# A change to a kernel

A Trainium2 kernel in raw Bass. Each change is traced through the code before it is run; then its result is given, and at the end why.

## The reference

~~~python
import numpy as np
import jax
import jax.numpy as jnp
def _softmax(x, axis=-1):
    return jax.nn.softmax(x, axis=axis)
def _gelu(x):
    return jax.nn.gelu(x, approximate=True)
def _silu(x):
    return jax.nn.silu(x)
def _sigmoid(x):
    return jax.nn.sigmoid(x)
def _layernorm(x, axis=-1, eps=1e-05):
    m = jnp.mean(x, axis=axis, keepdims=True)
    v = jnp.var(x, axis=axis, keepdims=True)
    return (x - m) / jnp.sqrt(v + eps)
def _scatter_add(tgt, idx, src, axis=0):
    return tgt.at[idx].add(src)
def _segment_sum(src, seg, n):
    return jax.ops.segment_sum(src, seg, n)
kernel_name = 'mk_seq_postln_d1_jaxref_r8_7b13cb'
def setup_inputs(seed: int=0):
    np.random.seed(seed)
    _w = jnp.asarray
    def _L0_attn_setup():
        import jax, jax.numpy as jnp
        import numpy as np
        B, S, HID = (1, 256, 512)
        NH, NKV = (32, 8)
        HD = HID // NH
        GROUPS = NH // NKV
        ROPE_THETA = 10000.0
        def _rope_cos_sin(seq_len, head_dim, dtype=jnp.float32):
            inv_freq = 1.0 / ROPE_THETA ** (jnp.arange(0, head_dim, 2, dtype=jnp.float32) / head_dim)
            t = jnp.arange(seq_len, dtype=jnp.float32)
            freqs = jnp.outer(t, inv_freq)
            emb = jnp.concatenate([freqs, freqs], axis=-1)
            return (jnp.cos(emb).astype(dtype), jnp.sin(emb).astype(dtype))
        def _rotate_half(x):
            x1, x2 = jnp.split(x, 2, axis=-1)
            return jnp.concatenate([-x2, x1], axis=-1)
        def _apply_rope(x, cos, sin):
            return x * cos[None, None] + _rotate_half(x) * sin[None, None]
        key = jax.random.key(seed)
        k1, k2, k3, k4, k5 = jax.random.split(key, 5)
        return {'hidden_states': jax.random.normal(k1, (B, S, HID), jnp.float32), 'Wq': jax.random.normal(k2, (NH * HD, HID), jnp.float32) * 0.02, 'Wk': jax.random.normal(k3, (NKV * HD, HID), jnp.float32) * 0.02, 'Wv': jax.random.normal(k4, (NKV * HD, HID), jnp.float32) * 0.02, 'Wo': jax.random.normal(k5, (HID, NH * HD), jnp.float32) * 0.02}
    _L0_attn_in = _L0_attn_setup()
    def _L0_ffn_setup():
        import jax, jax.numpy as jnp
        import numpy as np
        HID, INTER = (512, 1792)
        B, S = (2, 256)
        def _binary_diff_weight(w, base):
            d = w - base
            coeff = jnp.mean(jnp.abs(d))
            return base + coeff * jnp.sign(d)
        key = jax.random.key(seed)
        ks = jax.random.split(key, 7)
        return {'hidden_states': jax.random.normal(ks[0], (B, S, HID), dtype=jnp.float32), 'w1': jax.random.normal(ks[1], (INTER, HID), dtype=jnp.float32) * 0.02, 'mean_w1': jax.random.normal(ks[2], (INTER, HID), dtype=jnp.float32) * 0.02, 'w2': jax.random.normal(ks[3], (HID, INTER), dtype=jnp.float32) * 0.02, 'mean_w2': jax.random.normal(ks[4], (HID, INTER), dtype=jnp.float32) * 0.02, 'w3': jax.random.normal(ks[5], (INTER, HID), dtype=jnp.float32) * 0.02, 'mean_w3': jax.random.normal(ks[6], (INTER, HID), dtype=jnp.float32) * 0.02}
    _L0_ffn_in = _L0_ffn_setup()
    _d = {'L0_attn_hidden_states': _L0_attn_in['hidden_states'], 'L0_attn_Wq': _L0_attn_in['Wq'], 'L0_attn_Wk': _L0_attn_in['Wk'], 'L0_attn_Wv': _L0_attn_in['Wv'], 'L0_attn_Wo': _L0_attn_in['Wo'], 'L0_ffn_w1': _L0_ffn_in['w1'], 'L0_ffn_mean_w1': _L0_ffn_in['mean_w1'], 'L0_ffn_w2': _L0_ffn_in['w2'], 'L0_ffn_mean_w2': _L0_ffn_in['mean_w2'], 'L0_ffn_w3': _L0_ffn_in['w3'], 'L0_ffn_mean_w3': _L0_ffn_in['mean_w3']}
    _x0 = _d['L0_attn_hidden_states']
    _d['L0_attn_hidden_states'] = jax.random.normal(jax.random.fold_in(jax.random.key(seed), 1), (4, 512, 512), dtype=_x0.dtype)
    del _x0
    return _d
def reference(L0_attn_hidden_states, L0_attn_Wq, L0_attn_Wk, L0_attn_Wv, L0_attn_Wo, L0_ffn_w1, L0_ffn_mean_w1, L0_ffn_w2, L0_ffn_mean_w2, L0_ffn_w3, L0_ffn_mean_w3):
    def _L0_attn_ref(hidden_states, Wq, Wk, Wv, Wo):
        import jax, jax.numpy as jnp
        import numpy as np
        B, S, HID = (1, 256, 512)
        NH, NKV = (32, 8)
        HD = HID // NH
        GROUPS = NH // NKV
        ROPE_THETA = 10000.0
        def _rope_cos_sin(seq_len, head_dim, dtype=jnp.float32):
            inv_freq = 1.0 / ROPE_THETA ** (jnp.arange(0, head_dim, 2, dtype=jnp.float32) / head_dim)
            t = jnp.arange(seq_len, dtype=jnp.float32)
            freqs = jnp.outer(t, inv_freq)
            emb = jnp.concatenate([freqs, freqs], axis=-1)
            return (jnp.cos(emb).astype(dtype), jnp.sin(emb).astype(dtype))
        def _rotate_half(x):
            x1, x2 = jnp.split(x, 2, axis=-1)
            return jnp.concatenate([-x2, x1], axis=-1)
        def _apply_rope(x, cos, sin):
            return x * cos[None, None] + _rotate_half(x) * sin[None, None]
        bsz, q_len, _ = hidden_states.shape
        q = (hidden_states @ Wq.T).reshape(bsz, q_len, NH, HD).transpose(0, 2, 1, 3)
        k = (hidden_states @ Wk.T).reshape(bsz, q_len, NKV, HD).transpose(0, 2, 1, 3)
        v = (hidden_states @ Wv.T).reshape(bsz, q_len, NKV, HD).transpose(0, 2, 1, 3)
        cos, sin = _rope_cos_sin(q_len, HD, hidden_states.dtype)
        q = _apply_rope(q, cos, sin)
        k = _apply_rope(k, cos, sin)
        k = jnp.repeat(k, GROUPS, axis=1)
        v = jnp.repeat(v, GROUPS, axis=1)
        scale = 1.0 / jnp.sqrt(jnp.asarray(HD, hidden_states.dtype))
        logits = jnp.einsum('bhqd,bhkd->bhqk', q, k) * scale
        causal = jnp.tril(jnp.ones((q_len, q_len), dtype=bool))
        logits = jnp.where(causal[None, None], logits, jnp.finfo(logits.dtype).min)
        attn = jax.nn.softmax(logits, axis=-1)
        out = jnp.einsum('bhqk,bhkd->bhqd', attn, v)
        out = out.transpose(0, 2, 1, 3).reshape(bsz, q_len, NH * HD)
        return out @ Wo.T
    def _L0_ffn_ref(hidden_states, w1, mean_w1, w2, mean_w2, w3, mean_w3):
        import jax, jax.numpy as jnp
        import numpy as np
        HID, INTER = (512, 1792)
        B, S = (2, 256)
        def _binary_diff_weight(w, base):
            d = w - base
            coeff = jnp.mean(jnp.abs(d))
            return base + coeff * jnp.sign(d)
        W1 = _binary_diff_weight(w1, mean_w1)
        W2 = _binary_diff_weight(w2, mean_w2)
        W3 = _binary_diff_weight(w3, mean_w3)
        gate = jnp.einsum('bsh,ih->bsi', hidden_states, W1)
        up = jnp.einsum('bsh,ih->bsi', hidden_states, W3)
        h = jax.nn.silu(gate) * up
        return jnp.einsum('bsi,hi->bsh', h, W2)
    x = L0_attn_hidden_states
    x = _layernorm(x + _L0_attn_ref(x, L0_attn_Wq, L0_attn_Wk, L0_attn_Wv, L0_attn_Wo), axis=-1)
    x = _layernorm(x + _L0_ffn_ref(x, L0_ffn_w1, L0_ffn_mean_w1, L0_ffn_w2, L0_ffn_mean_w2, L0_ffn_w3, L0_ffn_mean_w3), axis=-1)
    return x
_drawn_inputs = setup_inputs
def setup_inputs(seed=0):
    import zlib
    import numpy as np
    out = dict(_drawn_inputs(seed))
    spreads = {}
    factors = {'L0_attn_Wq': 8.0, 'L0_attn_Wk': 8.0}
    for name, (base, spread) in spreads.items():
        noise = np.random.default_rng([zlib.crc32(name.encode()), seed]).standard_normal(out[name].shape)
        drawn = base * np.exp(spread * noise) if base else spread * noise
        out[name] = jnp.asarray(drawn.astype(out[name].dtype))
    for name, factor in factors.items():
        out[name] = (out[name] * factor).astype(out[name].dtype)
    return out
~~~

## The kernel

This version passes the check below. Parts that the changes do not touch are left out, as marked.

~~~python
from contextlib import ExitStack
import numpy as np
import concourse.bass as bass
from concourse import mybir
F32 = mybir.dt.float32
F32R = mybir.dt.float32r
BF16 = mybir.dt.bfloat16
ALU = mybir.AluOpType
ACT = mybir.ActivationFunctionType
AX_X = mybir.AxisListType.X
P = 128
B, S, D = 4, 512, 512
NH, NKV, HD = 32, 8, 16
GH = NH // NKV
F = 1792
KT = D // P
QT = S // P
NT = F // P
SCALE = float(HD) ** -0.5
EPS = 1e-5
MASKED = -3.0e38
ROWS = 6 * HD
Q_PARTS = (0, 0, 1, 1, 0, 2)
K_PARTS = (0, 1, 0, 1, 2, 0)
U1 = [(0, 0, 4), (1, 0, 2), (1, 2, 2)] + [(t, h, 1) for t in (2, 3) for h in range(GH)]
U2 = [(t, h, 1) for t in (0, 1) for h in range(GH)] + [(2, 0, 2), (2, 2, 2), (3, 0, 4)]
NU = len(U1)
LAST2 = [max(n for n, u in enumerate(U2) if u[0] == t) for t in range(QT)]
LAG = 2
NCO = NT
V_TILE, K_TILE = 5, 4
PROJECT = {0: (V_TILE, "cur"), 1: (2, "cur"), 2: (3, "cur"), 4: (0, "nxt"), 5: (K_TILE, "nxt"), 6: (1, "nxt")}
PROJECT_AT = (3, 5, 7, 9)
# ... lines 34 to 39 stand in the diff
X_LOAD = (0, 6)
FIRST_CO = (6, 10)
ROPE_AT = (9, 10)
ADD_AT, STAT_AT, MAX_AT, DEN_AT = 1, 3, 3, 2
ADD_LAST, STAT_LAST, MAX_LAST = 4, 5, 5
MAX_TURN, MAX_TURN_LAST = 3, 4
TURN_AT, TURN_COPY = 9, 1
ROPE_LAST = 0
TURN = {1: 0, 3: 1}
ROPES = {1: 3, 2: 4, 4: 5, 5: 6, 6: 7}
SPLIT_X = {(2, 10): (0, 1), (4, 0): (2,), (4, 1): (3,)}
FIRST = ((K_TILE, 0), (0, 1), (1, 2))
N_ROPE = 5
OUT_STEP = 4
NORM_EARLY = (2, 4)
WEIGHT_LOAD, WEIGHT_DIFF = 4, 6
SIGN_AT = {(7, 2): 0, (7, 5): 1, (7, 8): 2}
WEIGHT_AT = {(0, 0): 0, (0, 4): 1, (1, 0): 2}
GATE_AT = (1, 2, 3, 5, 6, 7, 8, 9)
TURN_AT_B = ((3, 5, 7, 9), (2, 4, 6, 8), (2, 4, 6, 8))
VECTOR_TURNS = (1, 3, 4, 5, 6, 7, 9, 11)
def uses(prev, cur, nxt):
    have, order = {"prev": prev, "cur": cur, "nxt": nxt}, []
    for st in range(NKV):
        if st == NKV - 1 and prev:
            order.append(("out", st))
        if cur if st else prev:
            order.append(("max", st))
        if st in PROJECT and have[PROJECT[st][1]]:
            order.append(("project", st))
        if st in TURN and cur:
            order.append(("turn", st))
# ... lines 72 to 76 left out
class Section:
# ... lines 78 to 92 left out
    def behind(self, st, lag):
        g = st - lag
        if g >= 0:
            return (self.b * NKV + g, g) if self.cur else None
        return (self.b * NKV + g, g + NKV) if self.prev else None
    def tile(self, st, lag):
        g = self.behind(st, lag)
# ... lines 100 to 117 left out
def layer(nc, xt, x, wqkv, wo, wall, cos, sin, ident, identf, mask, out):
    with ExitStack() as top:
        def sem(name):
            return top.enter_context(nc.semaphore(name))
# ... lines 122 to 127 left out
        wq_high = sem("wq_high")
        xn_in = sem("xn_in")
        xn_late = sem("xn_late")
        ready0 = sem("ready0")
        wsplit = sem("wsplit")
        xt_in = [sem(f"xt_in{i}") for i in range(2)]
        xhigh = sem("xhigh")
        xsplit = sem("xsplit")
        g_done = sem("g_done")
        g_free = sem("g_free")
        added = sem("added")
        hi_out = sem("hi_out")
        rest = sem("rest")
        mid_out = sem("mid_out")
        lo_out = sem("lo_out")
        q_in = [[sem(f"q_in{i}_{part}") for part in range(3)] for i in range(4)]
        k_kept = [sem(f"k_kept{part}") for part in range(3)]
        k_in = [sem(f"k_in{i}") for i in range(2)]
        p1_done = sem("p1_done")
        p1_free = sem("p1_free")
        max_split = sem("max_split")
        max_part = sem("max_part")
# ... lines 150 to 155 stand in the diff
        den_in = sem("den_in")
        den_inv = sem("den_inv")
        inv_kept = sem("inv_kept")
        inv_in = sem("inv_in")
        o_norm = sem("o_norm")
        o_high = sem("o_high")
        o_split = sem("o_split")
        co_in = [sem(f"co_in{i}") for i in range(2)]
        co_diff = sem("co_diff")
        co_abs = sem("co_abs")
        var_out = sem("var_out")
        std_out = sem("std_out")
        shift_out = sem("shift_out")
        x1_out = sem("x1_out")
        chain = sem("chain")
        t_done = sem("t_done")
        t_high = sem("t_high")
        t_copied = sem("t_copied")
        t_out = sem("t_out")
        w_in = [sem(f"w_in{i}") for i in range(2)]
        w_diff = sem("w_diff")
        w_sign = sem("w_sign")
# ... lines 178 to 193 left out
        PS = top.enter_context(nc.psum_tensor("PS", [P, 8, 512], F32))
# ... lines 195 to 213 left out
        inv_dram = nc.dram_tensor("inv_dram", (KT, 2 * GH, S), F32, kind="Internal").ap()
        k_dram = nc.dram_tensor("k_dram", (3, HD, NKV, S), BF16, kind="Internal").ap()
        with ExitStack() as ctx:
            def sb(name, shape, dt):
                return ctx.enter_context(nc.sbuf_tensor(name, shape, dt))
            NC = NH * HD + 2 * NKV * HD
            NM = 3 * GH * QT
            woH, woL = sb("woH", [P, KT, D], F32R), sb("woL", [P, KT, D], F32R)
            idb, mkw = sb("idb", [P, P], BF16), sb("mkw", [P, S], BF16)
            mk = mkw[:, S - P:S]
            Oe = sb("Oe", [P, S], F32)
            Oc = sb("Oc", [P, KT, S], F32)
            den, inv = sb("den", [P, 2 * GH * S // P], F32), sb("inv", [P, 2 * GH * S // P], F32)
            Inv = sb("Inv", [P, S], F32)
            OH, OL = sb("OH", [P, KT, S], F32R), sb("OL", [P, KT, S], F32R)
            negM = sb("negM", [P, 2, GH, QT], F32)
            mp_all = sb("mp", [P, P], BF16)
            mp = mp_all[:, 0:NM].rearrange("p (a h t) -> p a h t", a=3, h=GH)
            mT = sb("mT", [NM, P], BF16)
            with ExitStack() as first:
# ... lines 234 to 236 left out
                xH, xL = sb1("xH", [P, KT, S], F32R), sb1("xL", [P, KT, S], F32R)
                xraw = sb1("xraw", [P, 2, S], F32)
                cs, sn = sb1("cs", [P, S], F32), sb1("sn", [P, S], F32)
                vT = sb1("vT", [P, S], F32)
                masked = sb1("masked", [P, 3, S], BF16)
                rp = sb1("rp", [P, 2, S], F32)
                parts = sb1("parts", [P, 3, S], BF16)
                Qs, Ks = sb1("Qs", [P, NH, S], BF16), sb1("Ks", [P, NKV, S], BF16)
                Pt_all = sb1("Pt", [P, GH * sum(S - P * t for t in range(QT))], F32)
                V = sb1("V", [P, QT, NKV, 2 * HD], F32)
# ... lines 247 to 252 left out
            XH, XL = sb("XH", [P, B, KT, S], F32R), sb("XL", [P, B, KT, S], F32R)
            weight_buffers(1)
            sg = sb("sg", [P, 2, S], F32)
            hH, hL = sb("hH", [P, 2, S], F32R), sb("hL", [P, 2, S], F32R)
            hb, hf = sb("hb", [P, S], F32), sb("hf", [P, S], F32)
            raw = Qs[:].rearrange("p h s -> p (h s)").bitcast(F32)
            Q0 = NH * S // 2 - KT * (NC + D)
            raw_q = raw[:, Q0:Q0 + KT * NC].rearrange("p (k n) -> p k n", k=KT)
            raw_o = Oc
            Pt, at_ = [], 0
            for t in range(QT):
                w = S - P * t
                Pt.append(Pt_all[:, at_:at_ + GH * w].rearrange("p (h w) -> p h w", h=GH))
                at_ += GH * w
            def first_x(k):
                return xraw[:, k] if k < 2 else rp[:, k - 2]
            def first_parts(n):
                return masked if n == 1 else parts
# ... lines 271 to 273 left out
            def part_free(eng, ps, b, part):
                tile, times = before(ps, b)
                if tile == K_TILE:
                    eng.wait_ge(k_kept[part], times * 16)
                else:
                    eng.wait_ge(q_in[tile][part], times * 16 * Q_PARTS.count(part))
            def g_bank(parity):
                return PS[:, BANK_G + parity, :]
            def sections(run):
                run.section(Section(0, False, True, True))
                for b in range(1, B - 1):
                    run.section(Section(b, True, True, True))
                run.section(Section(B - 1, True, True, False))
                run.section(Section(B, True, False, False))
            with nc.Block() as block:
                @block.sync
                def _(sp):
                    for k in range(KT):
                        sp.dma_start(first_x(k), xt[0, :, k, :]).then_inc(x0_in[k], 16)
                        sp.dma_start(raw_q[:, k], wqkv[:, k]).then_inc(wq_in[k], 16)
                    for dst, src in ((cs[:], cos), (sn[:], sin), (idb[:], ident), (mk, mask), (idf[:], identf)):
                        sp.dma_start(dst, src).then_inc(raw_in, 16)
                    sp.dma_start(raw_o[:], wo).then_inc(wo_in, 16)
                    def load(i, par):
                        for t in range(3):
                            sp.dma_start(Wr[par][:, t], wall[t, i]).then_inc(w_in[par], 16)
                    def load_xt(b, k):
                        hold(sp, xsplit, b * KT + k - 1, passed)
                        sp.dma_start(xraw[:, k % 2, :], xt[b, :, k, :]).then_inc(xt_in[k % 2], 16)
                    def stack_q(i, r, part, done):
                        hold(sp, done, r + 1, passed)
# ... lines 305 to 311 stand in the diff
                        sp.dma_start(k_dram[part], parts[:, part, :]).then_inc(k_kept[part], 16)
                    def stack_k(b, half):
                        for part in range(3):
# ... lines 315 to 328 stand in the diff
                                stack_k(b, 0)
                        else:
                            stack_q(tile, r, part, done)
                    def keep_inverse(t):
                        if t:
                            hold(sp, den_inv, t[0] + 1, passed)
                            sp.dma_start(inv_dram[t[1]], inv[:]).then_inc(inv_kept, 16)
                    def spread(t):
                        if t:
                            hold(sp, o_norm, t[0] + 1, passed)
                            hold(sp, inv_kept, t[0] * 16 + 16, passed)
                            sp.dma_start(Inv[:], inv_dram[t[1]].unsqueeze(1).broadcast_to([2 * GH, HD, S])
                                         ).then_inc(inv_in, 16)
                    def gather(g):
                        hold(sp, o_split, g[0] // 2 + 1, passed)
                        if g[0] == 0:
                            sp.wait_ge(wo_split, KT)
                        for h in range(GH):
                            row = HD * (GH * (g[1] % 2) + h)
                            sp.dma_start(Oc[row:row + HD, g[1] // 2, :], Oe[2 * HD * h:2 * HD * h + HD, :]).then_inc(o_kept, 16)
                    def section(sec):
                        b = sec.b
                        for st in range(NKV):
# ... lines 352 to 354 left out
                            if st == 2 and sec.cur and sec.prev:
                                hold(sp, p2_done, b * NKV * NU, passed)
# ... lines 357 to 365 left out
                            if mine and ps in (4, 5, 6):
                                last = {4: 1, 5: 3, 6: 3}[ps]
                                hold(sp, p2_done, (b * NKV + last + 1) * NU, passed)
                            if mine and ps in (1, 2) and sec.prev:
                                last = {1: 5, 2: 7}[ps]
                                hold(sp, p2_done, (b * NKV + last + 1 - NKV) * NU, passed)
# ... lines 372 to 374 left out
                            g = sec.behind(st, 3)
                            if g:
# ... lines 377 to 379 left out
                                half = 64 * (g[1] % 2)
                                sp.dma_start(den[half:half + 64, :], Oe[HD:P:2 * HD, :].rearrange("h (c x) -> h c x", x=den.shape[1])
# ... lines 382 to 395 left out
                    for tile, r in FIRST:
                        for part in range(3):
                            if r != 1 or part == 0:
                                stacks(tile, 0, r, part)
# ... lines 400 to 412 left out
                @block.gpsimd
                def _(pool):
# ... lines 415 to 418 left out
                            pool.tensor_tensor(w[:, 0], w[:, 0], w[:, 1], ALU.subtract).then_inc(w_diff, 1)
                    def split_max(g):
                        m = negM[:, g[1] % 2]
                        hold(pool, max_in, g[0] * 16 + 16, passed)
                        hold(pool, p1_free, g[0] * NU + NU + 2, passed)
                        pool.tensor_copy(mp[:, 0], m).then_inc(max_part, 1)
                        pool.wait_ge(max_part, g[0] * 3 + 1)
                        pool.tensor_tensor(m, m, mp[:, 0], ALU.subtract).then_inc(max_part, 1)
                        hold(pool, max_part, g[0] * 3 + 2, passed)
                        pool.tensor_copy(mp[:, 1], m).then_inc(max_part, 1)
                        pool.wait_ge(max_part, g[0] * 3 + 3)
                        pool.tensor_tensor(mp[:, 2], m, mp[:, 1], ALU.subtract).then_inc(max_split, 1)
                    def rope_add(r, n):
                        pool.wait_ge(g_free, n + 3)
                        pool.tensor_tensor(rp[:, 0], rp[:, 0], rp[:, 1], ALU.add).then_inc(added, 1)
                    def remainder(r):
                        pool.wait_ge(hi_out, r + 1)
                        pool.tensor_tensor(rp[:, 1], rp[:, 0], parts[:, 0], ALU.subtract).then_inc(rest, 1)
                    def low(r):
                        pool.wait_ge(mid_out, r + 1)
                        pool.tensor_tensor(parts[:, 2], rp[:, 1], parts[:, 1], ALU.subtract).then_inc(lo_out, 1)
                    def split_x(b, k):
# ... lines 441 to 446 stand in the diff
                        o = Oc[:, t[1], :]
                        pool.tensor_tensor(o, o, Inv[:], ALU.mult).then_inc(o_norm, 1)
                    def diff(b, c):
                        pool.wait_ge(co_in[c % 2], (b * (NCO // 2) + c // 2 + 1) * 16)
                        pool.tensor_tensor(co[:, c % 2, 0], co[:, c % 2, 0], co[:, c % 2, 1],
                                           ALU.subtract).then_inc(co_diff, 1)
                    def section(sec):
                        b = sec.b
                        for st in range(NKV):
                            ps = st - 1 if st else 7
                            mine = ps in ROPES and sec.has(PROJECT[ps][1])
                            r = ROPES.get(ps, 0) + b * N_ROPE
                            if sec.behind(st, 1):
                                split_max(sec.behind(st, 1))
                            if not sec.prev and st == 0:
                                for k in range(KT):
                                    pool.wait_ge(wo_high, k + 1)
                                    pool.tensor_tensor(woL[:, k], raw_o[:, k], woH[:, k].bitcast(F32), ALU.subtract
                                                       ).then_inc(wo_split, 1)
                            if sec.nxt and st in (3, 4):
                                split_x(b + 1, 2 * st - 6)
                                split_x(b + 1, 2 * st - 5)
                            if mine:
# ... lines 470 to 475 stand in the diff
                            if t and st in NORM_EARLY:
                                normalise(t)
# ... lines 478 to 483 stand in the diff
                                normalise(t)
                            t = split_tile(sec, st)
                            if t:
# ... lines 487 to 492 stand in the diff
                                weight_diff(0, 1)
                        if sec.prev:
                            pool.wait_ge(var_out, b)
                            pool.tensor_tensor(rs[:], sd[:], expo[:], ALU.pow).then_inc(std_out, 1)
                            pool.wait_ge(std_out, b)
                            pool.tensor_tensor(shift[:], mean[:], rs[:], ALU.mult).then_inc(shift_out, 1)
                    for k in range(KT):
                        split_x(0, k)
                    sections(Run(pool, section))
                    with pool.Fori(1, PAIRS) as it:
                        weight_diff(it, 0)
                        weight_diff(it, 1)
                    def low_h(i):
                        par = SHARED[i] % 2
                        pool.wait_ge(h_high, i + 1)
                        pool.tensor_tensor(hL[:, par], hf[:], hH[:, par].bitcast(F32), ALU.subtract).then_inc(h_out, 1)
                    low_h(0)
                    low_h(1)
                    for b in range(B):
                        pool.wait_ge(var2_out, b + 1)
                        pool.tensor_tensor(rs[:], sd[:], expo[:], ALU.pow).then_inc(std2_out, 1)
                        pool.wait_ge(std2_out, b + 1)
# ... lines 515 to 517 left out
                @block.scalar
                def _(act):
# ... lines 520 to 532 left out
                    def pair(it, first, last):
                        for u in range(UNITS):
                            i, b = u // B, u % B
                            if not (last and u == UNITS - 1) and not (first and u == 0):
                                sigmoid(it * UNITS + u + 1, (u + 1) % 2)
                            if last and it * UNITS + u + 1 in SHARED:
# ... lines 539 to 543 left out
                            if b < 3 and not (last and i == 1) and not (first and i == 0):
                                sign(it * 6 + 3 * i + 3, (i + 1) % 2, b)
                            if last and i == 1:
# ... lines 547 to 554 left out
                    def high(r, to=parts, ro=rp):
                        act.wait_ge(added, r + 1)
                        act.activation(to[:, 0], ro[:, 0], ACT.Copy).then_inc(hi_out, 1)
                    def middle(r, to=parts, ro=rp):
                        act.wait_ge(rest, r + 1)
                        act.activation(to[:, 1], ro[:, 1], ACT.Copy).then_inc(mid_out, 1)
                    def exp_unit(g, n):
                        t, h, m = U2[n]
                        w = S - P * t
                        act.wait_ge(p2_done, g[0] * NU + n + 1)
                        if h == 0 and t % 2 == 0:
                            act.wait_ge(pv_done, g[0] * 2 + t // 2 + 1)
                        act.activation(Pt[t][:, h:h + m, :],
                                       PS[:, BANKS_P2[(g[0] * NU + n) % 3], 0:m * w].rearrange("p (m w) -> p m w", m=m),
                                       ACT.Exp, scale=SCALE).then_inc(exped, 1)
# ... lines 570 to 585 left out
                    def section(sec):
                        b = sec.b
                        for st in range(NKV):
# ... lines 589 to 591 left out
                            g = sec.behind(st, LAG)
# ... lines 593 to 598 left out
                            for n in range(NU):
# ... lines 600 to 612 left out
                                if n == (MAX_SEND_LAST if st == NKV - 1 else MAX_SEND) and sec.use("max", st):
                                    act.wait_ge(g_free, sec.use("max", st)[0] + 3)
                                    h = GH * sec.behind(st, 1)[1]
                                    act.dma_start(Qs[ROWS:ROWS + 3, h:h + GH, :], mT[:]).then_inc(max_in, 16)
                                if n == O_COPY and sec.behind(st, 3):
                                    o_copy(sec.behind(st, 3))
# ... lines 619 to 632 left out
                                        act.wait_ge(o_norm, t[0] + 2)
                                        act.activation(OH[:, t[1]], Oc[:, t[1]], ACT.Copy).then_inc(o_high, 1)
                            if not sec.cur and st == 4:
                                for t in range(3):
                                    sign(3, 1, t)
                        if sec.prev:
                            act.wait_ge(shift_out, b)
                            for t in (0, 1):
                                yt = y[:, (b - 1) * QT + t, :]
                                act.activation(yt, yt, ACT.Identity, bias=shift[:, t:t + 1], scale=rs[:, t:t + 1]
                                               ).then_inc(x1_out, 1)
                    for k in range(KT):
                        act.wait_ge(x0_in[k], 16)
                        act.activation(xH[:, k], first_x(k), ACT.Copy).then_inc(xhigh, 1)
                        act.wait_ge(wq_in[k], 16)
                        act.activation(wqH[:, k], raw_q[:, k], ACT.Copy).then_inc(wq_high, 1)
                    for n, (tile, r) in enumerate(FIRST):
                        if n == 2:
                            act.wait_ge(k_in[0], 96)
                        high(r, first_parts(n), first_rope(n))
                        middle(r, first_parts(n), first_rope(n))
                        if n == 1:
                            for part, done in ((1, mid_out), (2, lo_out)):
# ... lines 656 to 662 stand in the diff
                    with act.Fori(1, PAIRS - 1) as it:
                        pair(it, False, False)
                    pair(PAIRS - 1, False, True)
                @block.vector
                def _(dve):
                    flinks = [0, 0]
                    def flink(ins):
                        ins.then_inc(fchain, 1)
                        flinks[1] += 1
                        return flinks[0] + flinks[1]
                    def weights(n3, par, t):
                        dve.wait_ge(w_sign, n3 + t + 1)
                        w = Wr[par][:, t]
                        a = flink(dve.scalar_tensor_tensor(out=w[:, 0], in0=w[:, 0], scalar=coef[:, t:t + 1],
                                                          in1=w[:, 1], op0=ALU.mult, op1=ALU.add))
                        dve.wait_ge(fchain, a)
                        a = flink(dve.tensor_copy(WH[par][:, t], w[:, 0]))
                        dve.wait_ge(fchain, a)
                        dve.tensor_tensor(WL[par][:, t], w[:, 0], WH[par][:, t].bitcast(F32),
                                          ALU.subtract).then_inc(w_out, 1)
                    def silu(n, par):
                        dve.wait_ge(sig_out, n + 1)
# ... lines 685 to 720 left out
                    def pair(it, first, last):
                        if not first:
                            flinks[:] = [(it - 1) * FCH_PAIR + FCH_START, 0]
                        for u in range(UNITS):
# ... lines 725 to 731 left out
                            if not (last and u == UNITS - 1) and not (first and u < 2):
# ... lines 733 to 738 left out
                            elif b < 3 and not (last and i == 1) and not (first and i == 0):
# ... lines 740 to 743 left out
                            if last and i == 1:
                                norm(n, b)
                        assert first or last or flinks[1] == FCH_PAIR
# ... lines 747 to 773 left out
                    def rope_products(r, use, i):
                        ps, half = g_bank(use[1]), P // 2
# ... lines 776 to 780 left out
                        elif i == 1:
                            dve.tensor_tensor(rp[0:half, 1], ps[half:P, :], sn[0:half, :], ALU.mult)
                        else:
                            dve.tensor_tensor(rp[half:P, 1], ps[0:half, :], sn[half:P, :], ALU.mult).then_inc(g_free, 1)
                    def maxima(g, n):
                        t, h, m = U1[n]
                        w = P * (t + 1)
                        dve.wait_ge(p1_done, g[0] * NU + n + 1)
                        for i in range(m):
                            bank = PS[:, BANKS_P1[(g[0] * NU + n) % 2], i * w:(i + 1) * w]
                            least = dve.tensor_tensor_reduce(masked[:, (g[0] * NU + n) % 2, i * w:(i + 1) * w], bank,
                                                             mkw[:, S - w:S], -1.0, -MASKED,
# ... lines 793 to 798 left out
                    def turn_copy(half, use):
                        dve.wait_ge(g_done, use[0] + 1)
                        dve.tensor_copy(V[:, :, 4 * half:4 * half + 4, 0:HD],
                                        g_bank(use[1])[:, 0:2 * P].rearrange("p (t h d) -> p t h d", t=QT, d=HD)
# ... lines 803 to 819 left out
                    def first_product(n, i):
                        ps, ro, half = g_bank(n % 2), first_rope(n), P // 2
# ... lines 822 to 826 left out
                        elif i == 1:
                            dve.tensor_tensor(ro[0:half, 1], ps[half:P, :], sn[0:half, :], ALU.mult)
                        else:
                            dve.tensor_tensor(ro[half:P, 1], ps[0:half, :], sn[half:P, :], ALU.mult).then_inc(g_free, 1)
# ... lines 831 to 834 left out
                    def first_rest(n):
                        ro, to = first_rope(n), first_parts(n)
                        dve.wait_ge(hi_out, n + 1)
                        dve.tensor_tensor(ro[:, 1], ro[:, 0], to[:, 0], ALU.subtract).then_inc(rest, 1)
                    def first_low(n):
                        ro, to = first_rope(n), first_parts(n)
# ... lines 841 to 859 left out
                    def section(sec):
# ... lines 861 to 866 left out
                        for st in range(NKV):
# ... lines 868 to 875 left out
                            for n in range(NU):
# ... lines 877 to 884 left out
                                at = {ADD_AT: (st - 1, 0), STAT_AT: (st - 1, 1)}
                                if st == NKV - 1:
                                    at[ADD_LAST], at[STAT_LAST] = (st, 0), (st, 1)
                                if n in at and sec.use("out", at[n][0]):
                                    of = at[n][0]
                                    (add_out, statistics)[at[n][1]](b - 1, of - OUT_STEP, sec.use("out", of))
                                    if not sec.cur and n == STAT_AT and of < OUT_STEP + 2:
                                        weights(3, 1, of - OUT_STEP)
                                if n == (MAX_LAST if st == NKV - 1 else MAX_AT) and sec.use("max", st):
                                    max_copy(sec.behind(st, 1), sec.use("max", st))
                                if n == DEN_AT and t:
# ... lines 896 to 919 left out
                    dve.memset(Ks[:], 1.0).then_inc(ready0, 1)
# ... lines 921 to 923 left out
                    dve.memset(mkw[:, 0:S - P], 0.0)
                    for ring in (g_free, pv_done, co_abs, h_out):
                        dve.sem_inc(ring, 2)
                    for ring, free in ((p1_free, 2), (exped, 3), (o_out, 1), (o_norm, 1), (o_kept, 64), (max_in, 16), (o_split, 4),
# ... lines 928 to 941 left out
                @block.tensor
                def _(pe):
# ... lines 944 to 977 left out
                    def pair(it, last):
                        for u in range(UNITS):
# ... lines 980 to 982 left out
                            elif not last:
# ... lines 984 to 995 left out
                    def turn_last(half):
                        if half == 0:
                            pe.wait_ge(h_out, 5)
                            pe.wait_ge(x1_out, B * QT)
                        for n in range((B - 1) * KT + 2 * half, (B - 1) * KT + 2 * half + 2):
                            if half:
# ... lines 1002 to 1014 left out
                    def begin_ffn():
                        pe.wait_ge(t_out, (B - 1) * KT)
                        pe.wait_ge(exped, B * NKV * NU + 3)
# ... lines 1018 to 1027 left out
                    def turn(half, use, v_use):
                        hold(pe, g_free, use[0] + 1, passed)
                        hold(pe, g_free, v_use + 3, passed)
                        rows = slice(64 * half, 64 * half + 64)
                        for t in range(QT):
                            m = pe.transpose(g_bank(use[1])[:, 64 * t:64 * (t + 1)], vT[rows, P * t:P * (t + 1)],
                                             idf[rows, rows])
                        m.then_inc(g_done, 1)
                    def pass1(g, n):
                        t, h0, m = U1[n]
                        w = P * (t + 1)
                        bank = PS[:, BANKS_P1[(g[0] * NU + n) % 2], :]
                        pe.wait_ge(p1_free, g[0] * NU + n + 1)
                        for i in range(m):
                            last = pe.matmul(bank[:, i * w:(i + 1) * w], Qs[0:ROWS, GH * g[1] + h0 + i, P * t:P * (t + 1)],
                                             Ks[0:ROWS, g[1], 0:w], start=True, stop=True)
                        last.then_inc(p1_done, 1)
                    def max_transpose(g, use):
                        pe.wait_ge(max_split, g[0] + 1)
                        pe.wait_ge(g_free, use[0] + 1)
                        pe.transpose(g_bank(use[1]).bitcast(BF16)[:, 0:P], mp_all[:], idb[:]).then_inc(g_done, 1)
                    def pass2(g, n):
                        t, h0, m = U2[n]
                        w = S - P * t
                        bank = PS[:, BANKS_P2[(g[0] * NU + n) % 3], :]
                        pe.wait_ge(exped, g[0] * NU + n + 1)
# ... lines 1054 to 1068 stand in the diff
                                                 tile_position=(0, 32 * h))
                        last.then_inc(pv_done, 1)
                    def project_out(b, t, use, k):
                        if k == 0:
                            pe.wait_ge(g_free, use[0] + 1)
                            if t == 0:
                                pe.wait_ge(wo_split, KT)
                        pe.wait_ge(o_split, b * KT + k + 5)
                        c = slice(P * t, P * (t + 1))
                        m = three(g_bank(use[1]), OH[:, k, c], OL[:, k, c], woH[:, k], woL[:, k], k, KT)
                        if k == KT - 1:
                            m.then_inc(g_done, 1)
                    def section(sec):
                        b = sec.b
                        for st in range(NKV):
                            if sec.cur:
                                if st % 2 == 0:
                                    for part in range(3):
                                        pe.wait_ge(q_in[st // 2][part], (b + 1) * 16 * Q_PARTS.count(part))
                                if st == 0:
                                    pe.wait_ge(k_in[0], (b + 1) * 96)
                                elif st == 4 and sec.prev:
                                    pe.wait_ge(k_in[1], b * 96)
                            g2, g3 = sec.behind(st, LAG), sec.behind(st, LAG + 1)
                            g1 = (b * NKV + st, st) if sec.cur else None
                            up, out_use = sec.use("project", st), sec.use("out", st)
                            for n in range(NU):
# ... lines 1096 to 1104 left out
                                if not sec.cur and (st, n) in TURN_X1:
                                    m = TURN_X1[st, n]
                                    if m == 0:
                                        pe.wait_ge(p1_free, B * NKV * NU + 2)
# ... lines 1109 to 1112 left out
                                if n == NU - 1 and sec.use("coef", st):
# ... lines 1114 to 1128 left out
                                if n == (MAX_TURN_LAST if st == NKV - 1 else MAX_TURN) and sec.use("max", st):
                                    max_transpose(sec.behind(st, 1), sec.use("max", st))
# ... lines 1131 to 1145 left out
def lay_out(a):
    x = a["L0_attn_hidden_states"]
    xt = x.transpose(0, 2, 1).reshape(B, KT, P, S).transpose(0, 2, 1, 3)
    xn = x.reshape(B, QT, P, D).transpose(0, 2, 1, 3)
    wq = a["L0_attn_Wq"].reshape(QT, 8, HD, D).transpose(0, 2, 1, 3).reshape(NH * HD, D)
    wk = a["L0_attn_Wk"].reshape(NKV, HD, D).transpose(1, 0, 2).reshape(NKV * HD, D)
# ... lines 1152 to 1161 left out
def constants():
    inv = (1.0 / 10000.0 ** (np.arange(0, HD, 2, dtype=np.float32) / HD)).astype(np.float32)
    ang = np.outer(np.arange(S, dtype=np.float32), inv).astype(np.float32)
# ... lines 1165 to 1171 left out
def kernel(**inputs):
# ... lines 1173 to 1181 left out
    return r.results[0]["out"].transpose(0, 2, 1, 3).reshape(B, S, D)
~~~

## The check

Each version is built for the chip and then run in the instruction-level simulator with its race detector on. The run must end, and the outputs must be finite and agree with the reference within bounds. A version can fail by a data race, a semaphore race, a deadlock, NaN or inf, wrong values, a read of memory that it has not written, or a refusal by the build. The simulator fills memory that was never written with NaN and refuses most reads of bytes that still belong to an earlier tile.

## Change 1, to the kernel above

~~~diff
--- before.py
+++ after.py
@@ -34,6 +34,7 @@
 OUT_AT = {5: (0,), 7: (1,), 10: (2, 3)}
 OUT_LAST = {2: (0, 1), 4: (2, 3)}
 PV_LATE, PV_EARLY = 1, 10
+POOL_MASKS = (0,)
 O_COPY, O_HIGH, R_HIGH, R_MID = 6, 7, 3, 7
 ABS_AT = (8, 10)
 CO_LOAD, MAX_SEND, MAX_SEND_LAST = (0, 9), 5, 7
@@ -150,6 +151,7 @@
         max_in = sem("max_in")
         p2_done = sem("p2_done")
         exped = sem("exped")
+        cut_out = [sem(f"cut_out{i}") for i in range(QT)]
         pv_done = sem("pv_done")
         o_out = sem("o_out")
         o_kept = sem("o_kept")
@@ -305,7 +307,7 @@
                         for n in range(6):
                             if Q_PARTS[n] == part:
                                 src = first_parts(r) if isinstance(r, int) and r < len(FIRST) else parts
-                                sp.dma_start(Qs[HD * n:HD * (n + 1), 8 * i:8 * i + 8, :],
+                                sp.dma_start(Qs[n:ROWS:6, 8 * i:8 * i + 8, :],
                                              src[:, part, :]).then_inc(q_in[i][part], 16)
                     def keep_k(r, part, done):
                         hold(sp, done, r + 1, passed)
@@ -315,14 +317,14 @@
                             hold(sp, k_kept[part], b * 16, passed)
                         h = slice(4 * half, 4 * half + 4)
                         for n in range(6):
-                            sp.dma_start(Ks[HD * n:HD * (n + 1), h, :], k_dram[K_PARTS[n], :, h, :]).then_inc(k_in[half], 16)
+                            sp.dma_start(Ks[n:ROWS:6, h, :], k_dram[K_PARTS[n], :, h, :]).then_inc(k_in[half], 16)
                     def stacks(tile, b, r, part):
                         done = (hi_out, mid_out, lo_out)[part]
                         if tile == K_TILE and isinstance(r, int) and r == 0:
                             sp.wait_ge(done, 1)
                             for n in range(6):
                                 if K_PARTS[n] == part:
-                                    sp.dma_start(Ks[HD * n:HD * (n + 1), :, :], parts[:, part, :]).then_inc(k_in[0], 16)
+                                    sp.dma_start(Ks[n:ROWS:6, :, :], parts[:, part, :]).then_inc(k_in[0], 16)
                         elif tile == K_TILE:
                             keep_k(r, part, done)
                             if part == 2:
@@ -441,6 +443,12 @@
                         pool.wait_ge(xhigh, b * KT + k + 1)
                         pool.tensor_tensor(xL[:, k], xraw[:, k % 2] if b else first_x(k), xH[:, k].bitcast(F32), ALU.subtract
                                            ).then_inc(xsplit, 1)
+                    def cut(g, t):
+                        if g and t in POOL_MASKS:
+                            pool.wait_ge(exped, g[0] * NU + LAST2[t] + 4)
+                            block = Pt[t][:, :, 0:P]
+                            pool.affine_select(block, block, [[0, GH], [1, P]], ALU.is_ge, 0.0, base=0,
+                                               channel_multiplier=-1).then_inc(cut_out[t], 1)
                     def normalise(t):
                         pool.wait_ge(o_kept, t[0] * 128 + 192)
                         pool.wait_ge(inv_in, t[0] * 16 + 16)
@@ -470,6 +478,7 @@
                                 rope_add(r, sec.use("project", ps)[0])
                             if mine:
                                 remainder(r)
+                            cut(sec.behind(st, LAG), 0)
                             if sec.nxt and st:
                                 diff(b, 2 * st - 2)
                             t = sec.tile(st, 5)
@@ -478,6 +487,7 @@
                             if mine:
                                 part_free(pool, ps, b, 2)
                                 low(r)
+                            cut(sec.behind(st, LAG), 1)
                             if sec.nxt and st:
                                 diff(b, 2 * st - 1)
                             if t and st not in NORM_EARLY:
@@ -487,6 +497,7 @@
                                 pool.wait_ge(o_high, t[0] + 1)
                                 pool.tensor_tensor(OL[:, t[1]], Oc[:, t[1]], OH[:, t[1]].bitcast(F32), ALU.subtract
                                                    ).then_inc(o_split, 1)
+                            cut(sec.behind(st, LAG), 2)
                             if sec.cur and not sec.nxt and st == WEIGHT_DIFF:
                                 weight_diff(0, 0)
                             if not sec.cur and st == 4:
@@ -656,7 +667,7 @@
                                 act.wait_ge(done, n + 1)
                                 for m in range(6):
                                     if Q_PARTS[m] == part:
-                                        act.dma_start(Qs[HD * m:HD * (m + 1), 0:8, :], first_parts(n)[:, part, :]
+                                        act.dma_start(Qs[m:ROWS:6, 0:8, :], first_parts(n)[:, part, :]
                                                       ).then_inc(q_in[0][part], 16)
                     sections(Run(act, section))
                     pair(0, True, False)
@@ -1054,15 +1065,18 @@
                         if n == 0:
                             pe.wait_ge(max_in, g[0] * 16 + 32)
                         for i in range(m):
-                            pe.matmul(bank[:, i * w:(i + 1) * w], Ks[0:ROWS + 3, g[1], P * t:P * (t + 1)],
-                                      Qs[0:ROWS + 3, GH * g[1] + h0 + i, P * t:S], start=True, stop=False)
-                            last = pe.matmul(bank[:, i * w:i * w + P], mk, idb[:], start=False, stop=True)
+                            last = pe.matmul(bank[:, i * w:(i + 1) * w], Ks[0:ROWS + 3, g[1], P * t:P * (t + 1)],
+                                      Qs[0:ROWS + 3, GH * g[1] + h0 + i, P * t:S], start=True, stop=t in POOL_MASKS)
+                            if t not in POOL_MASKS:
+                                last = pe.matmul(bank[:, i * w:i * w + P], mk, idb[:], start=False, stop=True)
                         last.then_inc(p2_done, 1)
                     def pv(g, pair):
                         if pair == 0:
                             pe.wait_ge(o_out, g[0] + 1)
                         pe.wait_ge(exped, g[0] * NU + LAST2[2 * pair + 1] + 4)
                         for t in (2 * pair, 2 * pair + 1):
+                            if t in POOL_MASKS:
+                                pe.wait_ge(cut_out[t], g[0] + 1)
                             for h in range(GH):
                                 last = pe.matmul(PS[32 * h:32 * (h + 1), BANK_O, P * t:S], V[:, t, g[1], :],
                                                  Pt[t][:, h, :], start=(t == 0), stop=(t == QT - 1),
~~~

### Trace

1. Hunks in order.
 - `POOL_MASKS = (0,)`: key tile 0 only.
 - `cut_out`: QT = 4 new semaphores.
 - `stack_q`, `stack_k`, the first-K branch of `stacks`, and the scalar queue's first-Q loop: destination rows `HD*n:HD*(n+1)` become `n:ROWS:6` in Qs or Ks.
 - `cut`: an in-place `affine_select` on `Pt[t][:, :, 0:P]`, incrementing `cut_out[t]`.
 - Three calls of `cut` in the Pool section, for t = 0, 1, 2.
 - `pass2`: the mask matmul is dropped for t = 0, and `stop` becomes true on the first matmul.
 - `pv`: waits on `cut_out[0]`.

2. Row permutation. ROWS = 96. For n = 0 the slice is 0, 6, ..., 90; for n = 5 it is 5, 11, ..., 95. Each has 16 rows, and the six are disjoint and cover 0..95. Row n + 6d of Qs holds dim d of part `Q_PARTS[n]`, and the same row of Ks holds dim d of `K_PARTS[n]`. Both matmuls contract over `0:ROWS` or `0:ROWS + 3`, so the products pair as before in another order. Is a writer still in the old layout? The printed writers are tile Q by sync, first Q by scalar, first K, and later K through `k_dram`; all four are changed. Rows 96..98, written by `mT[:]`, lie outside every slice. No old-layout writer is visible.

3. Shape and legality of those DMAs. The source `src[:, part, :]` has 128 partitions of 512, with partition = d*8 + h because `wq` is laid out (HD, 8). The destination is [16, 8, 512] in order d, h, s, so both run through 65536 elements alike. The partition step of 6 is in dim 0. The Trainium skill's DMA rules say the partition comes from dim 0 alone and warn against later dims that step partitions; here later dims stay within a row. Compute engines need a dim-0 step of one row, but none uses the stepped slice: the matmuls read `0:ROWS`. The K source `k_dram[K_PARTS[n], :, h, :]` is [16, 4, 512] against a [16, 4, 512] destination.

4. Ordering of those writes. Increment counts stay: Q part 0 appears 3 times, part 1 twice, part 2 once, and PE waits `16 * Q_PARTS.count(part)` for each part. K gets six increments, 96. PE waits for every part before reading, so which rows belong to which part is immaterial. Reuse is held by `p2_done`, which covers all rows of the reader. Two DMAs in flight write interleaved but distinct partitions, so no byte is shared.

5. The mask itself. `pass2` puts keys on output partitions and queries on the free dim, with block 0:P the diagonal. For t = 0, w = 512 and `Pt[0]` is [128, 4, 512]; `block` is [128, 4, 128]. The pattern `[[0, GH], [1, P]]` with multiplier -1 and base 0 gives q - p, kept when >= 0, else 0.0. That is key <= query on the diagonal too, for all four heads. Queries 128..511 see all of keys 0..127, so the rest needs no mask. The operand is SBUF fp32 on Pool, away from PSUM. The input and output patterns coincide element for element, so the in-place form reads each element before replacing it.

6. PSUM group. With t = 0, `start=True, stop=True` on one matmul is a complete group. `last` is set on every loop trip, so `last.then_inc(p2_done, 1)` stays defined. For t = 1..3 the mask matmul remains. Units of t = 0 have m = 1 and w = 512, one bank exactly.

7. Does Pool wait for all writers? LAST2[0] = 3. `exped` starts at 3 (`(exped, 3)`), and unit n of g brings it to g*11 + n + 4. For g = 0 the wait is 7, after units 0..3; for g = 15 it is 172, and 165 + 3 + 4 = 172; for g = 31, 341 + 7 = 348 likewise. Scalar instructions are the sole later increments, issued on a strict FIFO. The first pass2 needs `exped` >= 1, so the initial increment precedes any exp.

8. Does PV read after the cut, and does the next exp write after PV? PE waits `cut_out[0]` >= g + 1 and one cut per g gives exactly that, since `cut` is called once per step with t = 0 and the other two calls fall out on `t in POOL_MASKS`. The next group's unit 0 has h == 0, t % 2 == 0 and waits `pv_done` >= 2g + 1 for its own g. With a start of 2, the previous group's pair 0 reaches 2(g-1) + 3 = 2g + 1. Pool's write is therefore ordered before the overwrite by way of PE.

9. Can the new waits close a cycle? At step st Pool does `split_max`, in steps 3 and 4 also two `split_x` calls where the section has a next batch, then `rope_add`, `remainder`, then `cut` for g = st - 2. `exp_unit` 3 runs on scalar in the same step. Scalar's `high` is at slot 3 (R_HIGH) and needs `added`, issued before the cut; `middle` at slot 7 needs `rest`, also before it. `low`, `diff`, `normalise` and the OL split come after the cut; on scalar and PE the last three feed scalar slots 7 and later (O_HIGH = 7, ABS_AT 8 and 10), or PE out slots 5, 7, 10, while `low` feeds the sync queue and VectorE. PE's last-step slots 2 and 4 need `o_split` values from tiles normalised by step 4. PE's pass2 unit 3 thus needs nothing behind the cut. `pv` pair 0 at slot 10 (PV_EARLY) waits for the cut, whose needs are all in earlier slots. The exact slot order within the loops is left out, but the constants leave room.

10. Section edges. In section B, `behind(st, 2)` gives g = 30, 31 for st = 0, 1 and None afterwards; in section 0 it is None for st < 2. The `if g and` test skips None, and a tuple (0, 0) is truthy, so group 0 is not skipped. 32 cuts meet 32 waits. Pool's end-of-section `var_out` wait comes after the step-7 cut.

11. Magnitude of unmasked scores. The subtracted maximum is causal, so future keys can give exp a positive argument. Wq and Wk carry a factor 8: q and k have deviation about sqrt(512)*0.16 = 3.6, so scaled logits have deviation about 13. Query 0 sees only key 0; a gap above 88.7 to the best of 127 future keys would give inf. With 128 query-0 rows, typical gaps reach 50 to 80, and a gap beyond 88 has perhaps one chance in seven. Even then, `affine_select` selects 0.0 rather than multiplying, so inf never reaches PV. A finite large value vanishes the same way. The remaining question is whether an intermediate inf would be reported.

12. Weighing. No certain fault stands. The riskiest new access is Pool's in-place write to `Pt[0]` between exp and PV, closed by `pe.wait_ge(cut_out[t], g[0] + 1)` together with the `pv_done` wait in `exp_unit`. The residual risks are exp overflow before the cut, ranked first, and a strict treatment of interleaved partition writes. The forecast is a pass.

Verdict before the run: it passes the check (chance of passing: 77 in 100).

### Result

The version produced NaN or inf.

~~~text
NonfiniteError: dt.float32@PS_set+1024:[[4096, 128], [1, 512]]_acted has 110 nonfinite elements, 0.1678466796875%
~~~

## Trying a fix

Step 11 found this: exp overflows on future keys left unmasked. The `_acted` output came from `PS` offset 1024, bank 2, [128, 512]; 110 of its 65536 elements are nonfinite. The later cut cannot help; scores must be bounded before `ACT.Exp`, without the mask matmul.

~~~diff
--- before.py
+++ after.py
@@ -153,4 +153,5 @@
         exped = sem("exped")
         cut_out = [sem(f"cut_out{i}") for i in range(QT)]
+        clipped = sem("clipped")
         pv_done = sem("pv_done")
         o_out = sem("o_out")
@@ -576,7 +577,12 @@
                         if h == 0 and t % 2 == 0:
                             act.wait_ge(pv_done, g[0] * 2 + t // 2 + 1)
-                        act.activation(Pt[t][:, h:h + m, :],
-                                       PS[:, BANKS_P2[(g[0] * NU + n) % 3], 0:m * w].rearrange("p (m w) -> p m w", m=m),
-                                       ACT.Exp, scale=SCALE).then_inc(exped, 1)
+                        to = Pt[t][:, h:h + m, :]
+                        scores = PS[:, BANKS_P2[(g[0] * NU + n) % 3], 0:m * w].rearrange("p (m w) -> p m w", m=m)
+                        if t in POOL_MASKS:
+                            act.activation(to, scores, ACT.Relu, scale=-SCALE).then_inc(clipped, 1)
+                            act.wait_ge(clipped, g[0] * GH + h + 1)
+                            act.activation(to, to, ACT.Exp, scale=-1.0).then_inc(exped, 1)
+                        else:
+                            act.activation(to, scores, ACT.Exp, scale=SCALE).then_inc(exped, 1)
                     def o_copy(g):
                         act.wait_ge(pv_done, g[0] * 2 + 4)
~~~

For tile 0, exp(-relu(-SCALE * x)) never exceeds 1. Allowed scores are at most zero after the maximum is subtracted, up to rounding, so they keep their values; Pool still zeroes future keys. Four units per group give `clipped` g * 4 + h + 1. The first write to `Pt[0]` keeps the `pv_done` guard, and `exped` still follows both reads. The remaining risks are one more semaphore and a fault in the Pool select that the overflow hid. Chance of passing: 86 in 100.

The patched version passed the check.

The run confirms the bounded exp, the `clipped` count and the Pool select together; the patched version was not run on a chip. The patch cures the overflow: every tile 0 exponent is now at most zero. It keeps the Pool cut and the dropped mask matmul, and adds one scalar instruction and one wait per tile 0 unit. Bank release still waits for `exped`, though the Relu is now the bank's last reader.

## Why change 1 failed

The rule is that subtracting a maximum bounds the exp only for the scores that the maximum covers; any other score needs a bound of its own before the exp, such as a mask or a clamp. The maximum in `maxima` is taken with `mkw`, so it covers causal keys only. Before the change, the `mk`, `idb[:]` matmul made the other scores of the diagonal block hugely negative before `ACT.Exp`. A select after the exp removes the value but not the overflow, and the check fires at the exp.

On a chip the exp may also give inf, but this was not run: the page "ScalarE: Activation LUTs" of the Trainium skill gives +Inf for an input of +Inf, while the inputs here are finite. By the code, every such element lies in the part `affine_select` fills with 0.0 before `pv`, so the output is likely unharmed (not run).

The trace in hindsight. Step 11 found the mechanism and then misjudged it. It put overflow at "perhaps one chance in seven", leaned on "inf never reaches PV", and left open whether an intermediate inf would be reported. Two things went unchecked.

First, only query 0 was counted, in its 128 rows. Any early query has a maximum over few keys, and each adds another 128 batch and head rows. With a logit deviation near 13, a difference of two has about 18.5, and 88.7 is under five such deviations. A larger query norm widens that further. The count found in a single bank is far above what this estimate gives, so the even spread it assumes is itself doubtful for these inputs.

Second, the check says "NaN or inf" and names no exemption for an intermediate. Step 12 still ranked this risk first yet forecast a pass. `ACT.Exp` on an unmasked block with a causal-only maximum has no safe bound above, and that alone showed the risk before the run.

The recounts in steps 7 and 8 (7, 172, 348 and 2g + 1) hold. The interleaved rows that step 12 also doubted remain in the patched version, which passed.

To carry over. When a causal mask moves from before the exp to after it, check whether the subtracted maximum also covers the masked keys. If it does not, clamp the exponent before the exp, or bound it over every query that has masked keys in the block with the test's weight factors. Count an inf at the exp itself as a failure of this check.
